# Low-rank attention plus top-two mixture of experts with a shared expert

A Trainium2 kernel in raw Bass, and a series of changes to it. Each change is traced through the code, then its result is given.

The kernel normalises tokens, applies attention over a low-rank projection, and adds a shared feed-forward block and top-two routed experts of fixed capacity. Each engine runs its own program inside one `nc.Block()`, and only semaphores order the engines. Statistics and `rstd` are formed in two groups given by `PASSES`, after which VectorE, Pool and ScalarE each normalise part of the tiles and PE transposes them. Operands are split into a rounded `_hi` part and a remainder `_lo`, so that PE sums three matmuls per product into one of eight PSUM banks. SyncE loads inputs and stores results, while Pool scatters rows into expert slots by indirect DMA.

## The inputs

The reference program's inputs, by name, type and shape:

~~~text
L0_attn_x: float32 [4, 512, 128]
L0_attn_U: float32 [128, 32]
L0_ffn_router_w: float32 [8, 128]
L0_ffn_rg: float32 [8, 128, 512]
L0_ffn_ru: float32 [8, 128, 512]
L0_ffn_rd: float32 [8, 512, 128]
L0_ffn_sg: float32 [128, 1024]
L0_ffn_su: float32 [128, 1024]
L0_ffn_sd: float32 [1024, 128]
~~~

## The kernel

This version passes the check below. Parts that the changes do not touch are left out, as marked.

~~~python
from contextlib import ExitStack
import concourse.bass as bass
from concourse import mybir
ALU = mybir.AluOpType
ACT = mybir.ActivationFunctionType
AX_X = mybir.AxisListType.X
F32 = mybir.dt.float32
F32R = mybir.dt.float32r
BF16 = mybir.dt.bfloat16
I32 = mybir.dt.int32
P = 128
LN_EPS = 1e-5
RMS_EPS = 1.1920928955078125e-07
CAP_FACTOR = 1.25
TOP_K = 2
def moe_attention_kernel(nc, x_in, U_in, rw_in, rg_in, ru_in, rd_in, sg_in, su_in, sd_in, out):
    B, S, D = x_in.shape
    R = U_in.shape[1]
    E, _, IR = rg_in.shape
    IS = sg_in.shape[1]
    assert D == P and S == 512 and R == 32 and TOP_K == 2
    T = B * S
    NT = T // P
    TG = S // P
    CAP = max(int(CAP_FACTOR * T / E), 1)
    CR = IR // P
    CS = IS // P
    NO_SLOT = E * CAP
    TAIL = CAP - 2 * P
    assert 0 < TAIL <= P and E <= 8
    PASSES = [(0,), (1, 2, 3)]
    pass_of = [i for i, gs in enumerate(PASSES) for _ in gs]
    assert len(pass_of) == B
    WARMING = 60
    EARLY = B - 1
    RW = D + 2
    XB = 5
    ON_DVE = [2, 3, 2, 2]
    ON_POOL = [1, 0, 1, 1]
    by_pool = [sum(ON_POOL[:g + 1]) for g in range(B)]
    WIDE = range(1, EARLY)
    NR = slice(3 * R, 3 * R + 4 * B)
    SPREAD = ()
    ORDER = [("block", b, c) for b in range(EARLY) for c in range(CS)]
# ... lines 45 to 50 left out
    FIRST = at["block", WIDE[0], 0]
    SPLIT = [q for q, (kind, i, _) in enumerate(ORDER) if kind == "expert" or i in WIDE]
    nth_split = {q: w for w, q in enumerate(SPLIT)}
    PARTS = 4
    LAG = 3
    JOBS = [("block", b) for b in WIDE] + [("expert", e) for e in range(E)]
    END = at["expert", E - 1, CR - 1]
    CLOSE = END + 2
    def down_step(q):
        return CLOSE if q == END else min(q + LAG, END + 1)
    def chunks_down(step):
        return [q for q in SPLIT if q != END and down_step(q) == step]
    def closing_chunk(job):
        kind, i = job
        return at[kind, i, (CS if kind == "block" else CR) - 1]
    def job_after(step):
        for n, job in enumerate(JOBS[:-1]):
            if down_step(closing_chunk(job)) + 1 == step:
                return n
        return None
    def width(q):
        return S if ORDER[q][0] == "block" else CAP
    DVE_WEIGHTS = 5
    DVE_DOWN_WEIGHTS = 4
    EW = 5
    RD = 4
    slots_dram = nc.dram_tensor("slots_dram", (E * CAP, RW), F32).ap()
    routed_dram = nc.dram_tensor("routed_dram", (2 * T, D), F32).ap()
# ... lines 79 to 81 left out
    with ExitStack() as ctx:
        def sb(name, shape, dt=F32):
            return ctx.enter_context(nc.sbuf_tensor(name, shape, dt))
        def sem(name):
            return ctx.enter_context(nc.semaphore(name))
        acc = sb("acc", [P, NT, D])
        row1 = sb("row1", [P, NT, RW + 1])
        row2 = sb("row2", [P, NT, RW])
# ... lines 90 to 92 left out
        xnT_lo = sb("xnT_lo", [P, T], F32R)
        ident = sb("ident", [P, P])
        fill = sb("fill", [P, RW])
        minus_ones = sb("minus_ones", [P, P])
# ... lines 97 to 114 left out
        half = sb("half", [P, 4 * B])
        rw_raw = sb("rw_raw", [E, D])
        U_raw = sb("U_raw", [P, R])
        UW_hi = sb("UW_hi", [P, 3 * R + E], F32R)
        UW_lo = sb("UW_lo", [P, 3 * R + E], F32R)
        U_hi, U_lo = [t[:, 0:3 * R].rearrange("p (j r) -> p j r", j=3) for t in (UW_hi, UW_lo)]
        rw_hi, rw_lo = [t[:, 3 * R:3 * R + E] for t in (UW_hi, UW_lo)]
        yL = sb("yL", [P, T], F32R)
        yR = sb("yR", [P, T], F32R)
        rden = sb("rden", [P, NT])
        stats = sb("stats", [P, NT, 6])
        mv = sb("mv", [P, NT, 2])
        ve = sb("ve", [P, 2, NT])
        minus_half = sb("minus_half", [P, 2, NT])
        rstd = sb("rstd", [P, 2, NT])
        nmr = sb("nmr", [P, NT])
        std = sb("std", [P, NT])
        rms = sb("rms", [P, NT])
        z = sb("z", [P, NT, E])
        z2 = sb("z2", [P, NT, E])
        key = sb("key", [P, NT, E])
        chosen = sb("chosen", [P, 2, NT, E])
        sel = sb("sel", [P, NT, E], BF16)
# ... lines 138 to 159 left out
        def weights_of(e):
            s = e % EW
            if s < 3:
                return ew_hi[:, s, :, :], ew_lo[:, s, :, :]
            return ew_more[:, s - 3, 0, :, :], ew_more[:, s - 3, 1, :, :]
        rd_raw = sb("rd_raw", [P, 2, CR, D])
        def down_weights_of(e):
            s = e % RD
            if s < 2:
                return rd_hi[:, s, :, :], rd_lo[:, s, :, :]
            return rd_more[:, s - 2, 0, :, :], rd_more[:, s - 2, 1, :, :]
# ... lines 171 to 184 left out
        with ExitStack() as room:
            probs = room.enter_context(nc.sbuf_tensor("probs", [P, 2, TG, S], F32))
            ysq = room.enter_context(nc.sbuf_tensor("ysq", [P, S], F32))
            norm_parts = room.enter_context(nc.sbuf_tensor("norm_parts", [P, S], F32R))
            lgT = room.enter_context(nc.sbuf_tensor("lgT", [P, S], F32))
        with ExitStack() as room:
            ew_more = room.enter_context(nc.sbuf_tensor("ew_more", [P, 2, 2, 2, IR], F32R))
            rd_more = room.enter_context(nc.sbuf_tensor("rd_more", [P, 2, 2, CR, D], F32R))
        with ExitStack() as room:
            routed = room.enter_context(nc.sbuf_tensor("routed", [P, 2, NT, D], F32))
        bank = [ctx.enter_context(nc.psum_tensor(f"bank{i}", [P, 512], F32)) for i in range(8)]
# ... lines 196 to 205 left out
        LR = slice(3 * R, 3 * R + E)
        FIRST_BANKS = [(0, 1), (2, 3), (4, 5), (6, 7), (1, 2), (1, 2), (3, 0), (1, 2)]
        assert len(FIRST_BANKS) == FIRST
        y_kept = turned_out
        BEGUN = 7
        AHEAD = 4
        def y_source(g):
            return y_kept if g == 2 else y_b[g]
        def gate_bank(q):
            return bank[FIRST_BANKS[q][0]] if q < FIRST else gate_b[(q - FIRST) % 2]
        def up_bank(q):
            return bank[FIRST_BANKS[q][1]] if q < FIRST else up_ring[(q - FIRST) % 3]
        rw_ps = bank[7][:, 2 * P:2 * P + E]
        assert 4 * E == P // B
        lg_ps = bank[0][:, :].rearrange("p (j g i) -> p j g i", j=TG, g=B)[:, :, :, 0:E]
        rank_cols = slice(NT * 2 * E, NT * 3 * E)
        rank_ps = bank[0][:, rank_cols].rearrange("p (e t) -> p e t", e=E)
        tot_ps = bank[0][:, NT * 3 * E:NT * 4 * E]
        x_in_s = [sem(f"x_loaded{g}") for g in range(B)]
        x_second_half = sem("x_second_half")
        rw_loaded, U_loaded = sem("rw_loaded"), sem("U_loaded")
        sw_loaded = [sem(f"sw_loaded{h}") for h in range(CS // 2)]
        sd_loaded = sem("sd_loaded")
# ... lines 229 to 236 left out
        row2_copied = sem("row2_copied")
        routed_zeroed = sem("routed_zeroed")
        out_written = sem("out_written")
        pool_step = sem("pool_step")
        ids_set, ident_set, consts = sem("ids_set"), sem("ident_set"), sem("consts")
        fill_set, fill_zeroed = sem("fill_set"), sem("fill_zeroed")
        ones_set, slot0_set = sem("ones_set"), sem("slot0_set")
        dve_step = sem("dve_step")
        ve_ready = sem("ve_ready")
        power_set = sem("power_set")
        rstd_ready, nmr_ready = sem("rstd_ready"), sem("nmr_ready")
        xn_ready = sem("xn_ready")
        xn_ready_act, xn_ready_pool = sem("xn_ready_act"), sem("xn_ready_pool")
        lgT_zeroed = sem("lgT_zeroed")
        rw_turned, rw_hi_s, rw_ready = sem("rw_turned"), sem("rw_hi_s"), sem("rw_ready")
        U_hi_s, U_ready = sem("U_hi_s"), sem("U_ready")
        xnT_turned, xnT_hi_s, xnT_ready = sem("xnT_turned"), sem("xnT_hi_s"), sem("xnT_ready")
        lgT_copied, lg_done = sem("lgT_copied"), sem("lg_done")
        y_kept_s = sem("y_kept_s")
# ... lines 256 to 279 left out
        def wait_expert_weights(engine, e):
            if e < DVE_WEIGHTS:
                engine.wait_ge(ew_split_dve, 2 * (e + 1))
            else:
                engine.wait_ge(ew_split_pool, e - DVE_WEIGHTS + 1)
        def wait_expert_down_weights(engine, e):
            if e < DVE_DOWN_WEIGHTS:
                engine.wait_ge(rd_split_dve, e + 1)
            else:
                engine.wait_ge(rd_split_pool, e - DVE_DOWN_WEIGHTS + 1)
        block = ctx.enter_context(nc.Block())
        @block.sync
        def _(sp):
            def load_expert_weights(e, s):
                sp.dma_start(ew_raw[:, s, 0, :], rg_in[e]).then_inc(ew_loaded[s], 16)
                sp.dma_start(ew_raw[:, s, 1, :], ru_in[e]).then_inc(ew_loaded[s], 16)
            def load_down(e, s):
                sp.dma_start(rd_raw[:, s, :, :], rd_in[e].rearrange("(c p) d -> p c d", p=P)
                             ).then_inc(rd_loaded[s], 16)
            def load_slots(e):
                s = e % XB
                rows = slots_dram[e * CAP:(e + 1) * CAP, :]
                sp.dma_start(xg[:, e % XB, 0:2, :], rows[0:2 * P, :].rearrange("(p r) d -> p r d", r=2)
                             ).then_inc(xg_loaded[s], 16)
                sp.dma_start(xg[0:TAIL, e % XB, 2, :], rows[2 * P:CAP, :]).then_inc(xg_loaded[s], 16)
            def load_x(g):
                sp.dma_start(acc[:, TG * g:TG * g + TG, :], x_v[g]).then_inc(x_in_s[g], 16)
            def load_shared(h, first, last):
                cols = slice(2 * P * first, 2 * P * last)
                sp.dma_start(sw_raw[:, 0, cols], sg_in[:, cols]).then_inc(sw_loaded[h], 16)
                sp.dma_start(sw_raw[:, 1, cols], su_in[:, cols]).then_inc(sw_loaded[h], 16)
            for i, loaded in ((0, x_in_s[0]), (2, x_second_half)):
                sp.dma_start(acc[:, i:i + 2, :], x_v[0][:, i:i + 2, :]).then_inc(loaded, 16)
            load_x(1)
            load_shared(0, 0, 1)
            for g in range(2, B):
                load_x(g)
            load_shared(1, 1, 2)
            sp.dma_start(rw_raw[:, :], rw_in).then_inc(rw_loaded, 16)
            sp.dma_start(U_raw[:, :], U_in).then_inc(U_loaded, 16)
            load_shared(2, 2, 3)
            load_shared(3, 3, 4)
            sp.wait_ge(fill_set, 1)
            sp.wait_ge(fill_zeroed, 1)
            sp.dma_start(slots_dram.rearrange("(p a) d -> p a d", p=P),
                         fill[:, :].rearrange("p (o d) -> p o d", o=1).to_broadcast([P, E * CAP // P, RW])
                         ).then_inc(slots_emptied, 16)
            sp.dma_start(sd[:, :, :], sd_in.rearrange("(c p) d -> p c d", p=P)).then_inc(sd_loaded, 16)
# ... lines 328 to 339 left out
            def next_expert_weights(e):
                wait_expert_weights(sp, e - 2)
                load_expert_weights(e, e % 2)
            def next_down(e):
                wait_expert_down_weights(sp, e - 2)
                load_down(e, e % 2)
            def next_slots(e):
                before = e - XB
                sp.wait_ge(eo_written[before % 2], 48 * (before // 2 + 1))
                load_slots(e)
            def load_routed(k):
                for g in range(B):
                    sp.dma_start(routed[:, k, TG * g:TG * g + TG, :].rearrange("p t d -> p (t d)"), routed_v[k, g]
                                 ).then_inc(routed_loaded[k][g], 16)
# ... lines 354 to 376 left out
            for g in range(B - 1):
                sp.wait_ge(summed, B + g + 1)
                sp.dma_start(out_v[g], acc[:, TG * g:TG * g + TG, :]).then_inc(out_written, 16)
            for h in range(2):
                sp.wait_ge(block_added, B + h)
                sp.dma_start(out_v[B - 1][:, 2 * h:2 * h + 2, :],
                             acc[:, TG * (B - 1) + 2 * h:TG * (B - 1) + 2 * h + 2, :]).then_inc(out_written, 16)
            sp.wait_ge(out_written, 16 * (B + 1))
        @block.gpsimd
        def _(pool):
            steps = [0]
            def after(ins):
                steps[0] += 1
                ins.then_inc(pool_step, 1)
                pool.wait_ge(pool_step, steps[0])
            G = nc.gpsimd
            G.iota(fill[:, 1:2].bitcast(I32), pattern=[[0, 1]], base=2 * T, channel_multiplier=0
# ... lines 394 to 398 left out
            after(G.memset(ones_f[:, :], 1.0))
            G.affine_select(out=ident[:, :], in_=ones_f[:, :], compare_op=ALU.is_equal,
                            fill=0.0, base=0, pattern=[[-1, P]], channel_multiplier=1).then_inc(ident_set, 1)
            G.affine_select(out=tri[:, :], in_=minus_ones[:, :], compare_op=ALU.is_ge,
                            fill=0.0, base=0, pattern=[[-1, P]], channel_multiplier=1)
            pool.wait_ge(ident_set, 1)
            rows = ident[:, NR].rearrange("p (i k) -> p i k", k=2)
            G.tensor_tensor(row_pairs[:, :], rows[:, :, 0], rows[:, :, 1], ALU.add)
            los = ident[:, NR].rearrange("p (i k) -> p i k", k=4)
            after(G.tensor_tensor(lo_rows[:, :], los[:, :, 1], los[:, :, 2], ALU.add))
            after(G.tensor_tensor(lo_pairs[:, :], lo_rows[:, 0:2], lo_rows[:, 2:4], ALU.add))
            after(G.tensor_tensor(minus_lo[:, :], lo_pairs[:, 0:1], lo_pairs[:, 1:2], ALU.add))
            G.tensor_scalar(minus_lo[:, :], minus_lo[:, :], -1.0, None, ALU.mult)
            G.affine_select(out=seg[:, :].rearrange("p (e t) -> p e t", e=E),
                            in_=ones_f[:, 0:E * NT].rearrange("p (e t) -> p e t", e=E),
                            compare_op=ALU.is_gt, fill=0.0, base=0,
                            pattern=[[0, E], [1, NT]], channel_multiplier=0).then_inc(consts, 1)
            pool.wait_ge(consts, 1)
            G.memset(minus_half[:, :, :], -0.5).then_inc(power_set, 1)
            pool.wait_ge(power_set, 1)
            G.memset(xg[TAIL:P, :, 2, :], 0.0).then_inc(xg_padded, 1)
            pool.wait_ge(xg_padded, 1)
            G.memset(lgT[:, :], 0.0).then_inc(lgT_zeroed, 1)
            def split_shared(i):
                cols = slice(2 * P * i, 2 * P * (i + 1))
                pool.wait_ge(sw_hi_s, i + 1)
                G.tensor_tensor(sw_lo[:, :, cols], sw_raw[:, :, cols], sw_hi[:, :, cols].bitcast(F32),
                                ALU.subtract).then_inc(sw_ready, 1)
            def normalize(g):
                t = TG * g + ON_DVE[g]
                pool.wait_ge(rstd_ready, pass_of[g] + 1)
                G.tensor_scalar(xn[:, t, :], acc[:, t, :], mv[:, t, 0:1], rstd[:, 0, t:t + 1],
                                ALU.subtract, ALU.mult).then_inc(xn_ready_pool, 1)
            def rstd_of(gs):
                ts = slice(TG * gs[0], TG * (gs[-1] + 1))
                pool.wait_ge(ve_ready, pass_of[gs[0]] + 1)
                G.tensor_tensor(rstd[:, :, ts], ve[:, :, ts], minus_half[:, :, ts], ALU.pow).then_inc(rstd_ready, 1)
            rstd_of(PASSES[0])
            normalize(0)
            split_shared(0)
            split_shared(1)
            rstd_of(PASSES[1])
            pool.wait_ge(U_hi_s, 1)
            for j in range(3):
                last = G.tensor_tensor(U_lo[:, j, :], U_raw[:, :], U_hi[:, j, :].bitcast(F32), ALU.subtract)
            last.then_inc(U_ready, 1)
            pool.wait_ge(sw_ready_dve, 1)
            normalize(2)
            normalize(3)
            after(G.tensor_tensor(std[:, :], ve[:, 0, :], rstd[:, 0, :], ALU.mult))
            G.tensor_tensor(rms[:, :], std[:, :], rstd[:, 1, :], ALU.mult).then_inc(rms_ready, 1)
            split_shared(3)
            def route_places():
                pool.wait_ge(later_ready, 1)
                after(G.tensor_scalar(later_i[:, :], later[:, :], float(T), None, ALU.mult))
                G.tensor_tensor(row1[:, :, 1].bitcast(I32), place_i[:, 0, :], later_i[:, :], ALU.add)
                after(G.tensor_tensor(row2[:, :, 1].bitcast(I32), place_i[:, 1, :], later_i[:, :], ALU.subtract))
            def route_gap():
                pool.wait_ge(m2_ready, 1)
                after(G.tensor_tensor(gap[:, :], m2[:, :], m1[:, :], ALU.subtract))
                G.tensor_scalar(gap[:, :], gap[:, :], -87.5, None, ALU.max).then_inc(e2_asked, 1)
            def route_weights():
                pool.wait_ge(e2_ready, 1)
                after(G.tensor_scalar(row1[:, :, 0], th[:, :], -0.5, 0.5, ALU.mult, ALU.add))
                after(G.tensor_tensor(row2[:, :, 0], row1[:, :, 0], e2[:, :], ALU.mult))
            route_gap()
            pool.wait_ge(second_ready, 1)
            G.tensor_scalar(ends[:, :, :], experts[:, :, :], float(CAP), float(CAP), ALU.mult, ALU.add
                            ).then_inc(ends_ready, 1)
            route_places()
            route_weights()
            pool.wait_ge(slots_emptied, 16)
            pool.wait_ge(xn_ready, B)
            pool.wait_ge(xn_ready_act, B)
            pool.wait_ge(xn_ready_pool, by_pool[B - 1])
            pool.wait_ge(row2_copied, 16)
            pool.wait_ge(slots_ready, 1)
            for t in range(NT):
                for k, row in enumerate((row1, row2)):
# ... lines 478 to 480 left out
            def split_weights(e):
                pool.wait_ge(ew_hi_s, 2 * (e + 1))
                hi, lo = weights_of(e)
                G.tensor_tensor(lo, ew_raw[:, e % 2, :, :], hi.bitcast(F32), ALU.subtract).then_inc(ew_split_pool, 1)
            def split_down_weights(e):
                pool.wait_ge(rd_hi_s, e + 1)
                hi, lo = down_weights_of(e)
                G.tensor_tensor(lo, rd_raw[:, e % 2, :, :], hi.bitcast(F32), ALU.subtract).then_inc(rd_split_pool, 1)
            def write_routed(e):
                pool.wait_ge(eo_ready, e + 1)
                for r in range(3):
                    n = P if r < 2 else TAIL
                    G.indirect_dma_start(
                        routed_dram, bass.IndirectOffsetOnAxis(xg[0:n, e % XB, r, 1:2].bitcast(I32), 0),
                        eo[0:n, e % 2, r, :], None,
                        bounds_check=2 * T - 1, oob_is_err=False).then_inc(eo_written[e % 2], 16)
            pool.wait_ge(routed_zeroed, 16)
            for e in range(E):
                if e + EW < E:
                    split_weights(e + EW)
                write_routed(e)
                if e + RD < E:
                    split_down_weights(e + RD)
        @block.scalar
        def _(act):
            C = nc.scalar
            def normalize(g):
                act.wait_ge(nmr_ready, pass_of[g] + 1)
                for t in range(TG * g + ON_DVE[g] + ON_POOL[g], TG * g + TG):
                    last = C.activation(xn[:, t, :], acc[:, t, :], ACT.Identity, bias=nmr[:, t:t + 1],
                                        scale=rstd[:, 0, t:t + 1])
                last.then_inc(xn_ready_act, 1)
            def turned_hi(g):
                act.wait_ge(xnT_turned, g + 1)
                C.copy(xnT_hi[:, S * g:S * g + S], tokens_b[g][:, :]).then_inc(xnT_hi_s, 1)
            def y_hi(g):
                cols = slice(S * g, S * g + S)
                C.copy(yL[0:3 * R, cols], y_source(g)[0:3 * R, :])
                C.copy(yR[0:3 * R, cols], y_source(g)[0:3 * R, :]).then_inc(y_hi_s, 1)
            def keep_y():
                act.wait_ge(y_done, 3)
                C.copy(y_kept[0:3 * R, :], y_b[2][0:3 * R, :]).then_inc(y_kept_s, 1)
            def square_y(g):
                own, copy = slice(R * g, R * g + R), slice(R * min(g, 2), R * min(g, 2) + R)
                if g == 2:
                    act.wait_ge(y_kept_s, 1)
# ... lines 527 to 529 left out
            def copy_logits(g):
                act.wait_ge(y_done, g + 1)
                C.copy(lgT[R * g:R * g + E, :], y_b[g][LR, :]).then_inc(lgT_copied, 1)
            def n_hi():
                act.wait_ge(n_done, 1)
                C.copy(norm_parts[NR, :], norm_b[NR, :]).then_inc(nhi_ready, 1)
            def n_left(g):
                act.wait_ge(norm_split, 1)
                C.activation(yL[NR, S * g:S * g + S], norm_parts[NR, :].bitcast(F32), ACT.Identity,
                             bias=first_two[g][NR, :], scale=last_two[g][NR, :]).then_inc(yL_ready, 1)
            def first_n_right():
                C.activation(yR[NR, 0:S], norm_parts[NR, :].bitcast(F32), ACT.Identity,
                             bias=last_two[0][NR, :], scale=first_two[0][NR, :]).then_inc(first_yR, 1)
            def exps(b, js=range(TG)):
                for j in js:
                    t = TG * b + j
                    act.wait_ge(score_done, t + 1)
                    if j == 0 and b >= 2:
                        act.wait_ge(att_done, 2 * (b - 1))
                    C.activation(probs[:, b % 2, j, :], bank[j][:, :], ACT.Exp, scale=2.0
                                 ).then_inc(prob_ready, 1)
            def silu_chunk(q):
                act.wait_ge(gate_done, q + 1)
                if q >= 2:
                    act.wait_ge(hid_ready, q - 1)
                n = width(q)
                C.activation(silu[:, q % 2, 0:n], gate_bank(q)[:, 0:n], ACT.Silu).then_inc(silu_ready, 1)
# ... lines 557 to 562 left out
            def copy_out(job):
                q = closing_chunk(JOBS[job])
                act.wait_ge(parts_used, nth_split[q] + 1)
                act.wait_ge(turned, job)
                C.copy(turned_out[:, 0:width(q)], sums_b[:, 0:width(q)]).then_inc(out_copied, 1)
# ... lines 568 to 583 left out
            def slots_hi(e):
                act.wait_ge(xg_turned, e + 1)
                if e >= 2:
                    act.wait_ge(chunk_done, at["expert", e - 2, CR - 1] + 1)
                C.copy(xgT_hi[:, e % 2, :], turn_b[0][:, 0:CAP]).then_inc(xg_hi_s, 1)
            def round_shared(i):
                cols = slice(2 * P * i, 2 * P * (i + 1))
                act.wait_ge(sw_loaded[i], 32)
                C.copy(sw_hi[:, :, cols], sw_raw[:, :, cols]).then_inc(sw_hi_s, 1)
            normalize(0)
            round_shared(0)
            turned_hi(0)
            round_shared(1)
            act.wait_ge(U_loaded, 16)
            for j in range(3):
                last = C.copy(U_hi[:, j, :], U_raw[:, :])
            last.then_inc(U_hi_s, 1)
            act.wait_ge(rw_turned, 1)
            C.copy(rw_hi, rw_ps).then_inc(rw_hi_s, 1)
            round_shared(2)
            silu_chunk(0)
            normalize(1)
            silu_chunk(1)
            normalize(2)
            turned_hi(1)
            silu_chunk(2)
            normalize(3)
            silu_chunk(3)
            turned_hi(2)
            silu_chunk(4)
# ... lines 614 to 631 left out
            C.activation(e2[:, :], gap[:, :], ACT.Exp)
            C.activation(th[:, :], gap[:, :], ACT.Tanh, scale=0.5).then_inc(e2_ready, 1)
            n_left(0)
            first_n_right()
# ... lines 636 to 685 left out
        def _(dve):
            steps = [0]
            V = nc.vector
            def mark(ins):
                steps[0] += 1
                ins.then_inc(dve_step, 1)
            def settle():
                dve.wait_ge(dve_step, steps[0])
            def then(ins):
                mark(ins)
                settle()
            V.memset(fill[:, 0:1], 0.0)
            V.memset(fill[:, 2:RW], 0.0).then_inc(fill_zeroed, 1)
# ... lines 699 to 709 left out
            def stats_of(g):
                dve.wait_ge(x_in_s[g], 16)
                for t in range(TG * g, TG * g + TG):
                    if t == 2:
                        dve.wait_ge(x_second_half, 16)
                    last = V.bn_stats(stats[:, t, :], acc[:, t, :])
                mark(last)
            def variances_of(gs):
                settle()
                ts = slice(TG * gs[0], TG * (gs[-1] + 1))
                for t in range(ts.start, ts.stop):
                    last = V.bn_aggr(mv[:, t, :], stats[:, t, :])
                then(last)
                V.tensor_scalar(ve[:, 0, ts], mv[:, ts, 1], LN_EPS, None, ALU.add)
                V.tensor_scalar(ve[:, 1, ts], mv[:, ts, 1], 1.0 + RMS_EPS, LN_EPS * RMS_EPS, ALU.mult, ALU.add
                                ).then_inc(ve_ready, 1)
            def split_router():
                dve.wait_ge(rw_hi_s, 1)
                V.tensor_tensor(rw_lo, rw_ps, rw_hi.bitcast(F32), ALU.subtract).then_inc(rw_ready, 1)
            def shifts_of(gs):
                ts = slice(TG * gs[0], TG * (gs[-1] + 1))
                dve.wait_ge(rstd_ready, pass_of[gs[0]] + 1)
                V.scalar_tensor_tensor(out=nmr[:, ts], in0=mv[:, ts, 0], scalar=-1.0, in1=rstd[:, 0, ts],
                                       op0=ALU.mult, op1=ALU.mult).then_inc(nmr_ready, 1)
            def normalize(g):
                for t in range(TG * g, TG * g + ON_DVE[g]):
                    last = V.tensor_scalar(xn[:, t, :], acc[:, t, :], mv[:, t, 0:1], rstd[:, 0, t:t + 1],
                                           ALU.subtract, ALU.mult)
                last.then_inc(xn_ready, 1)
            def turned_lo(g):
                cols = slice(S * g, S * g + S)
                dve.wait_ge(xnT_hi_s, g + 1)
                V.tensor_tensor(xnT_lo[:, cols], tokens_b[g][:, :], xnT_hi[:, cols].bitcast(F32),
                                ALU.subtract).then_inc(xnT_ready, 1)
            def per_token(ap):
                return ap.rearrange("p (t o) -> p t o", o=1).to_broadcast([P, NT, E])
            ids = e_ids[:, :].rearrange("p (o e) -> p o e", o=1).to_broadcast([P, NT, E])
            def route_logits():
                dve.wait_ge(lg_done, 1)
                V.tensor_tensor(z[:, :, :].rearrange("p (g j) e -> p j g e", g=B),
                                lg_ps,
                                rms[:, :].rearrange("p (g j o) -> p j g o", g=B, o=1
                                                    ).to_broadcast([P, TG, B, E]), ALU.mult).then_inc(logits_read, 1)
                dve.wait_ge(logits_read, 1)
                mark(V.tensor_reduce(m1[:, :], z[:, :, :], AX_X, ALU.max))
            def route_first():
                settle()
                then(V.tensor_tensor(key[:, :, :], z[:, :, :], per_token(m1[:, :]), ALU.is_lt))
                then(V.scalar_tensor_tensor(out=z2[:, :, :], in0=key[:, :, :], scalar=float(E), in1=ids,
                                            op0=ALU.mult, op1=ALU.add))
                then(V.tensor_reduce(i1, z2[:, :, :], AX_X, ALU.min))
                mark(V.tensor_tensor(chosen[:, 0, :, :], ids, per_token(i1), ALU.is_equal))
            def route_next():
                settle()
                then(V.scalar_tensor_tensor(out=z2[:, :, :], in0=chosen[:, 0, :, :], scalar=-1e38, in1=z[:, :, :],
                                            op0=ALU.mult, op1=ALU.add))
                V.tensor_reduce(m2[:, :], z2[:, :, :], AX_X, ALU.max).then_inc(m2_ready, 1)
                dve.wait_ge(m2_ready, 1)
                mark(V.tensor_tensor(key[:, :, :], z2[:, :, :], per_token(m2[:, :]), ALU.is_lt))
            def route_second():
                settle()
                then(V.scalar_tensor_tensor(out=z2[:, :, :], in0=key[:, :, :], scalar=float(E), in1=ids,
                                            op0=ALU.mult, op1=ALU.add))
                V.tensor_reduce(i2, z2[:, :, :], AX_X, ALU.min).then_inc(second_ready, 1)
            def route_chosen():
                dve.wait_ge(second_ready, 1)
                then(V.tensor_tensor(chosen[:, 1, :, :], ids, per_token(i2), ALU.is_equal))
                V.tensor_tensor(sel[:, :, :], chosen[:, 0, :, :], chosen[:, 1, :, :], ALU.add
                                ).then_inc(sel_ready, 1)
            def route_order():
                V.tensor_tensor(later[:, :], i1, i2, ALU.is_gt).then_inc(later_ready, 1)
            def copy_last_logits():
                dve.wait_ge(lgT_zeroed, 1)
                dve.wait_ge(y_done, B)
                V.tensor_copy(lgT[R * (B - 1):R * (B - 1) + E, :], y_b[B - 1][LR, :]).then_inc(lgT_copied, 1)
            def route_slots():
                flat = lambda a: a.rearrange("p e t -> p (e t)")
                dve.wait_ge(rank_done, 1)
                then(V.tensor_tensor_scan(flat(incl[:, :, :]), seg[:, :], tot_ps, 0.0, ALU.mult, ALU.add))
                V.tensor_tensor(pos[:, :, :], incl[:, :, :], rank_ps, ALU.add).then_inc(pos_ready, 1)
                dve.wait_ge(pos_ready, 1)
                every = pos[:, :, :].rearrange("p e t -> p t e").rearrange("p (o t) e -> p o t e", o=1)
# ... lines 792 to 795 left out
                V.scalar_tensor_tensor(out=slot_i[:, :, :], in0=over[:, :, :], scalar=float(NO_SLOT),
                                       in1=slot_f[:, :, :], op0=ALU.mult, op1=ALU.max).then_inc(slots_ready, 1)
            def y_lo(g):
                cols = slice(S * g, S * g + S)
# ... lines 800 to 805 left out
            def n_lo():
                dve.wait_ge(nhi_ready, 1)
                V.scalar_tensor_tensor(out=norm_parts[NR, :], in0=norm_parts[NR, :].bitcast(F32),
                                       scalar=minus_lo[NR, 0:1], in1=norm_b[NR, :],
                                       op0=ALU.mult, op1=ALU.add).then_inc(norm_split, 1)
            def n_right(g):
                dve.wait_ge(norm_split, 1)
                V.tensor_scalar(yR[NR, S * g:S * g + S], norm_parts[NR, :].bitcast(F32),
                                first_two[g][NR, :], last_two[g][NR, :], ALU.mult, ALU.add
                                ).then_inc(y_ready, 1)
# ... lines 816 to 825 left out
            def mult_chunk(q):
                kind, i, c = ORDER[q]
                n, up = width(q), up_bank(q)
                dve.wait_ge(silu_ready, q + 1)
                dve.wait_ge(chunk_done, q + 1)
                hid = up[:, 0:n] if q in nth_split else hid_s[:, c, :]
                V.tensor_tensor(hid, up[:, 0:n], silu[:, q % 2, 0:n], ALU.mult).then_inc(hid_ready, 1)
            def split_lo(q):
                w, n = nth_split[q], width(q)
                dve.wait_ge(hid_hi_s, w + 1)
                V.tensor_tensor(hid_lo[:, w % PARTS, 0:n], up_bank(q)[:, 0:n],
                                hid_hi[:, w % PARTS, 0:n].bitcast(F32), ALU.subtract).then_inc(hid_split, 1)
            def split_weights(e, w):
                dve.wait_ge(ew_hi_s, 2 * e + w + 1)
                hi, lo = weights_of(e)
                V.tensor_tensor(lo[:, w, :], ew_raw[:, e % 2, w, :], hi[:, w, :].bitcast(F32), ALU.subtract
                                ).then_inc(ew_split_dve, 1)
            def split_down_weights(e):
                dve.wait_ge(rd_hi_s, e + 1)
                hi, lo = down_weights_of(e)
                V.tensor_tensor(lo, rd_raw[:, e % 2, :, :], hi.bitcast(F32), ALU.subtract).then_inc(rd_split_dve, 1)
            def slots_lo(e):
                dve.wait_ge(xg_hi_s, e + 1)
                V.tensor_tensor(xgT_lo[:, e % 2, :], turn_b[0][:, 0:CAP],
                                xgT_hi[:, e % 2, :].bitcast(F32), ALU.subtract).then_inc(xg_ready, 1)
            def block_sum(b):
# ... lines 852 to 854 left out
                else:
                    dve.wait_ge(turned, JOBS.index(("block", b)) + 1)
                    dve.wait_ge(att_added, 2 * (b + 1))
                    source = turn_b[1]
                a = acc[:, TG * b:TG * b + TG, :].rearrange("p t d -> p (t d)")
                V.tensor_tensor(a, source[:, :], a, ALU.add).then_inc(block_added, 1)
            def expert_out(e):
                dve.wait_ge(turned, JOBS.index(("expert", e)) + 1)
                if e >= 2:
                    dve.wait_ge(eo_written[e % 2], 48 * (e // 2))
                V.tensor_tensor(eo[:, e % 2, :, :], turn_b[1][:, 0:3 * D].rearrange("p (r d) -> p r d", r=3),
                                xg[:, e % XB, :, 0:1].to_broadcast([P, 3, D]), ALU.mult).then_inc(eo_ready, 1)
            def end_block_sum(h):
                dve.wait_ge(end_down, h + 1)
                t = TG * (B - 1) + 2 * h
                a = acc[:, t:t + 2, :].rearrange("p t d -> p (t d)")
                V.tensor_tensor(a, (turn_b[0], sums_b)[h][:, 0:2 * D], a, ALU.add).then_inc(block_added, 1)
            def add_routed(k, g):
                if g < B - 1:
                    dve.wait_ge(block_added, g + 1)
                dve.wait_ge(routed_loaded[k][g], 16)
                ts = slice(TG * g, TG * g + TG)
                V.tensor_tensor(acc[:, ts, :], routed[:, k, ts, :], acc[:, ts, :], ALU.add).then_inc(summed, 1)
            stats_of(0)
            variances_of(PASSES[0])
            shifts_of(PASSES[0])
            normalize(0)
            stats_of(1)
            stats_of(2)
            turned_lo(0)
            stats_of(3)
            variances_of(PASSES[1])
            split_router()
            shifts_of(PASSES[1])
            normalize(1)
            mult_chunk(0)
            third = slice(4 * P, 6 * P)
            dve.wait_ge(sw_hi_s, 3)
            V.tensor_tensor(sw_lo[:, :, third], sw_raw[:, :, third], sw_hi[:, :, third].bitcast(F32), ALU.subtract
                            ).then_inc(sw_ready_dve, 1)
            normalize(2)
            mult_chunk(1)
            normalize(3)
# ... lines 898 to 982 left out
        def _(pe):
            M = nc.tensor.matmul
            def parts(o, w_hi, w_lo, m_hi, m_lo):
                M(o, w_hi, m_hi, start=True, stop=False)
                M(o, w_hi, m_lo, start=False, stop=False)
                return M(o, w_lo, m_hi, start=False, stop=True)
            def warm(n):
                with pe.Fori(0, n, 5):
                    for _ in range(5):
                        M(bank[0][:, 0:P], ones_bf[:, :], ones_bf[:, :], start=True, stop=True)
            def turn(g):
                pe.wait_ge(xn_ready, g + 1)
                pe.wait_ge(xn_ready_act, g + 1)
                pe.wait_ge(xn_ready_pool, by_pool[g])
                if g == 1:
                    pe.wait_ge(silu_ready, 1)
                elif g == 2:
                    pe.wait_ge(hid_ready, 2)
                elif g == 3:
                    pe.wait_ge(xnT_ready, 2)
                for j in range(TG):
                    last = nc.tensor.transpose(tokens_b[g][:, P * j:P * j + P], xn[:, TG * g + j, :],
                                               ident[:, :])
                last.then_inc(xnT_turned, 1)
# ... lines 1007 to 1023 left out
            def norms():
                pe.wait_ge(ysq_ready, B)
                M(norm_b[NR, :], half[:, :], ysq[:, :], start=True, stop=True).then_inc(n_done, 1)
# ... lines 1027 to 1102 left out
            def first_chunk():
                w_hi, w_lo = sw_hi[:, :, 0:P], sw_lo[:, :, 0:P]
                m_hi, m_lo = xnT_hi[:, 0:S], xnT_lo[:, 0:S]
                gate, up = gate_bank(0)[:, :], up_bank(0)[:, :]
                pe.wait_ge(sw_hi_s, 1)
                pe.wait_ge(xnT_hi_s, 1)
                M(gate, w_hi[:, 0, :], m_hi, start=True, stop=False)
                M(up, w_hi[:, 1, :], m_hi, start=True, stop=False)
                pe.wait_ge(sw_ready, 1)
                M(gate, w_lo[:, 0, :], m_hi, start=False, stop=False)
                M(up, w_lo[:, 1, :], m_hi, start=False, stop=False)
                pe.wait_ge(xnT_ready, 1)
                M(gate, w_hi[:, 0, :], m_lo, start=False, stop=True).then_inc(gate_done, 1)
                M(up, w_hi[:, 1, :], m_lo, start=False, stop=True).then_inc(chunk_done, 1)
            def up_of_block(b, c, between=None):
                pe.wait_ge(xnT_ready, b + 1)
                last_part = None
                if b == 0 and c // 2 == 2:
                    pe.wait_ge(sw_hi_s, 3)
                    last_part = lambda: pe.wait_ge(sw_ready_dve, 1)
                elif b == 0:
                    pe.wait_ge(sw_ready, min(c // 2 + 1, 3))
                up_chunk(at["block", b, c], lambda m: sw_hi[:, m, P * c:P * c + P],
                         lambda m: sw_lo[:, m, P * c:P * c + P],
                         xnT_hi[:, S * b:S * b + S], xnT_lo[:, S * b:S * b + S], between, last_part)
# ... lines 1128 to 1149 left out
            def down_end_block():
# ... lines 1151 to 1154 left out
                down_tile(first[:, 0:D], 0, range(CS - 2))
                pe.wait_ge(out_copied, len(JOBS))
                down_tile(second[:, 0:D], 2, range(CS - 2))
                pe.wait_ge(hid_ready, at["block", b, CS - 1] + 1)
# ... lines 1159 to 1181 left out
            def turn_out(job):
# ... lines 1183 to 1191 left out
                for i in range(TG if JOBS[job][0] == "block" else 3):
                    last = nc.tensor.transpose(turn_b[1][:, P * i:P * i + P],
                                               turned_out[:, P * i:P * i + P], ident[:, :])
                last.then_inc(turned, 1)
            def turn_slots(e):
# ... lines 1197 to 1201 left out
                for r in range(3):
                    last = nc.tensor.transpose(turn_b[0][:, P * r:P * r + P], xg[:, e % XB, r, 2:RW], ident[:, :])
                last.then_inc(xg_turned, 1)
            def up_of_expert(e, c):
                wait_expert_weights(pe, e)
                pe.wait_ge(xg_ready, e + 1)
                hi, lo = weights_of(e)
                up_chunk(at["expert", e, c], lambda m: hi[:, m, P * c:P * c + P],
                         lambda m: lo[:, m, P * c:P * c + P], xgT_hi[:, e % 2, :], xgT_lo[:, e % 2, :])
            pe.wait_ge(ones_set, 1)
            warm(WARMING)
            pe.wait_ge(consts, 1)
            turn(0)
            warm(10)
            first_chunk()
            pe.wait_ge(rw_loaded, 16)
            nc.tensor.transpose(rw_ps, rw_raw[:, :], ident[0:E, 0:E]).then_inc(rw_turned, 1)
            up_of_block(0, 1)
            up_of_block(0, 2)
            up_of_block(0, 3)
            turn(1)
            up_of_block(0, 4)
            turn(2)
            pe.wait_ge(U_ready, 1)
            project(0)
            turn(3)
# ... lines 1228 to 1250 left out
            attend(3, 1)
            for q in range(FIRST, len(ORDER)):
                kind, i, c = ORDER[q]
                if kind == "block":
# ... lines 1255 to 1268 left out
_INS = ['L0_attn_x', 'L0_attn_U', 'L0_ffn_router_w', 'L0_ffn_rg', 'L0_ffn_ru', 'L0_ffn_rd',
        'L0_ffn_sg', 'L0_ffn_su', 'L0_ffn_sd']
_OUTS = [((4, 512, 128), 'float32')]
def kernel(**inputs):
# ... lines 1273 to 1278 left out
    for name in _INS:
        a = _np.ascontiguousarray(inputs[name])
        arrays[f"in_{name}_dram"] = a
        args.append(nc.dram_tensor(f"in_{name}_dram", a.shape, _mybir.dt.from_np(a.dtype), kind="ExternalInput").ap())
    for i, (shape, dtype) in enumerate(_OUTS):
        dt = _mybir.dt.from_np(_np.dtype(dtype))
        args.append(nc.dram_tensor(f"out_{i}_dram", shape, dt, kind="ExternalOutput").ap())
# ... lines 1286 to 1290 left out
~~~

## The check

Each version is built for the chip and then run in the instruction-level simulator with its race detector on. The run must end, and the outputs must be finite and agree with the reference within bounds. A version can fail by a data race (a PSUM bank conflict among them), a semaphore race, a deadlock, NaN or inf, wrong values, a read of memory that it has not written, or a refusal by the build. The simulator fills memory that was never written with NaN and refuses most reads of bytes that still belong to an earlier tile.

## Change 1, to the kernel above

~~~diff
--- before.py
+++ after.py
@@ -125,7 +125,10 @@
         stats = sb("stats", [P, NT, 6])
         mv = sb("mv", [P, NT, 2])
         ve = sb("ve", [P, 2, NT])
-        minus_half = sb("minus_half", [P, 2, NT])
+        root = sb("root", [P, 2, NT])
+        nw_a = sb("nw_a", [P, 2, NT])
+        nw_b = sb("nw_b", [P, 2, NT])
+        nw_c = sb("nw_c", [P, 2, NT])
         rstd = sb("rstd", [P, 2, NT])
         nmr = sb("nmr", [P, NT])
         std = sb("std", [P, NT])
@@ -243,7 +246,7 @@
         ones_set, slot0_set = sem("ones_set"), sem("slot0_set")
         dve_step = sem("dve_step")
         ve_ready = sem("ve_ready")
-        power_set = sem("power_set")
+        root_ready = sem("root_ready")
         rstd_ready, nmr_ready = sem("rstd_ready"), sem("nmr_ready")
         xn_ready = sem("xn_ready")
         xn_ready_act, xn_ready_pool = sem("xn_ready_act"), sem("xn_ready_pool")
@@ -414,8 +417,6 @@
                             compare_op=ALU.is_gt, fill=0.0, base=0,
                             pattern=[[0, E], [1, NT]], channel_multiplier=0).then_inc(consts, 1)
             pool.wait_ge(consts, 1)
-            G.memset(minus_half[:, :, :], -0.5).then_inc(power_set, 1)
-            pool.wait_ge(power_set, 1)
             G.memset(xg[TAIL:P, :, 2, :], 0.0).then_inc(xg_padded, 1)
             pool.wait_ge(xg_padded, 1)
             G.memset(lgT[:, :], 0.0).then_inc(lgT_zeroed, 1)
@@ -429,16 +430,11 @@
                 pool.wait_ge(rstd_ready, pass_of[g] + 1)
                 G.tensor_scalar(xn[:, t, :], acc[:, t, :], mv[:, t, 0:1], rstd[:, 0, t:t + 1],
                                 ALU.subtract, ALU.mult).then_inc(xn_ready_pool, 1)
-            def rstd_of(gs):
-                ts = slice(TG * gs[0], TG * (gs[-1] + 1))
-                pool.wait_ge(ve_ready, pass_of[gs[0]] + 1)
-                G.tensor_tensor(rstd[:, :, ts], ve[:, :, ts], minus_half[:, :, ts], ALU.pow).then_inc(rstd_ready, 1)
-            rstd_of(PASSES[0])
             normalize(0)
             split_shared(0)
             split_shared(1)
-            rstd_of(PASSES[1])
             pool.wait_ge(U_hi_s, 1)
+            pool.wait_ge(rstd_ready, len(PASSES))
             for j in range(3):
                 last = G.tensor_tensor(U_lo[:, j, :], U_raw[:, :], U_hi[:, j, :].bitcast(F32), ALU.subtract)
             last.then_inc(U_ready, 1)
@@ -504,6 +500,10 @@
         @block.scalar
         def _(act):
             C = nc.scalar
+            def root_of(gs):
+                ts = slice(TG * gs[0], TG * (gs[-1] + 1))
+                act.wait_ge(ve_ready, pass_of[gs[0]] + 1)
+                C.activation(root[:, :, ts], ve[:, :, ts], ACT.Sqrt, scale=0.25).then_inc(root_ready, 1)
             def normalize(g):
                 act.wait_ge(nmr_ready, pass_of[g] + 1)
                 for t in range(TG * g + ON_DVE[g] + ON_POOL[g], TG * g + TG):
@@ -590,6 +590,7 @@
                 cols = slice(2 * P * i, 2 * P * (i + 1))
                 act.wait_ge(sw_loaded[i], 32)
                 C.copy(sw_hi[:, :, cols], sw_raw[:, :, cols]).then_inc(sw_hi_s, 1)
+            root_of(PASSES[0])
             normalize(0)
             round_shared(0)
             turned_hi(0)
@@ -601,6 +602,7 @@
             act.wait_ge(rw_turned, 1)
             C.copy(rw_hi, rw_ps).then_inc(rw_hi_s, 1)
             round_shared(2)
+            root_of(PASSES[1])
             silu_chunk(0)
             normalize(1)
             silu_chunk(1)
@@ -726,9 +728,16 @@
             def split_router():
                 dve.wait_ge(rw_hi_s, 1)
                 V.tensor_tensor(rw_lo, rw_ps, rw_hi.bitcast(F32), ALU.subtract).then_inc(rw_ready, 1)
-            def shifts_of(gs):
+            def rstd_of(gs):
                 ts = slice(TG * gs[0], TG * (gs[-1] + 1))
-                dve.wait_ge(rstd_ready, pass_of[gs[0]] + 1)
+                n = pass_of[gs[0]] + 1
+                dve.wait_ge(root_ready, n)
+                then(V.reciprocal(nw_a[:, :, ts], root[:, :, ts]))
+                then(V.tensor_tensor(nw_b[:, :, ts], nw_a[:, :, ts], ve[:, :, ts], ALU.mult))
+                then(V.scalar_tensor_tensor(out=nw_c[:, :, ts], in0=nw_b[:, :, ts], scalar=0.25,
+                                            in1=root[:, :, ts], op0=ALU.mult, op1=ALU.add))
+                V.reciprocal(rstd[:, :, ts], nw_c[:, :, ts]).then_inc(rstd_ready, 1)
+                dve.wait_ge(rstd_ready, n)
                 V.scalar_tensor_tensor(out=nmr[:, ts], in0=mv[:, ts, 0], scalar=-1.0, in1=rstd[:, 0, ts],
                                        op0=ALU.mult, op1=ALU.mult).then_inc(nmr_ready, 1)
             def normalize(g):
@@ -877,7 +886,7 @@
                 V.tensor_tensor(acc[:, ts, :], routed[:, k, ts, :], acc[:, ts, :], ALU.add).then_inc(summed, 1)
             stats_of(0)
             variances_of(PASSES[0])
-            shifts_of(PASSES[0])
+            rstd_of(PASSES[0])
             normalize(0)
             stats_of(1)
             stats_of(2)
@@ -885,7 +894,7 @@
             stats_of(3)
             variances_of(PASSES[1])
             split_router()
-            shifts_of(PASSES[1])
+            rstd_of(PASSES[1])
             normalize(1)
             mult_chunk(0)
             third = slice(4 * P, 6 * P)
~~~

The change moves the computation of `rstd` from a power on Pool to a ScalarE square root refined by reciprocals and a correction step on VectorE. Two things are to be checked: whether `root_of(PASSES[1])`, at its place in the ScalarE stream, can run without a circle of waits, and whether `rstd_of` yields `ve` to the power -1/2 with every intermediate complete before it is read.

Ahead of `root_of(PASSES[1])` ScalarE waits on loads, `ve_ready` 1, `nmr_ready` 1, `xnT_turned` 1 and `rw_turned` 1. `xnT_turned` comes from `turn(0)`, which needs `normalize(0)` from three engines. `rw_turned` comes after `first_chunk()`, which needs `sw_hi_s`, `xnT_hi_s`, `sw_ready` and `xnT_ready` at 1. VectorE gives `xnT_ready` in `turned_lo(0)` and goes on to `variances_of(PASSES[1])`, which raises `ve_ready` to 2; its earlier `rstd_of(PASSES[0])` needs from another engine only `root_ready` 1. Pool gives `sw_ready` before its new wait for `rstd_ready` 2, which VectorE raises behind `split_router()`, whose `rw_hi_s` ScalarE gives ahead of the second root. None of these needs the second root, so no circle closes.

With s for the square root of `ve`, `scale=0.25` makes `root` s/2. Then `nw_a` is 2/s, `nw_b` is 2·ve/s, and `nw_c` is ve/(2s) + s/2, a Newton step towards s. Its reciprocal is `rstd`. All three intermediates stand in `then`, which waits on `dve_step`. `root_ready` follows ScalarE's own wait on `ve_ready`, so `ve` is complete too. `nmr` reads `rstd` behind `dve.wait_ge(rstd_ready, n)`.

Verdict: it passes the check.

Result: the version passed the check.

## Change 2, on top of change 1

~~~diff
--- before.py
+++ after.py
@@ -1220,6 +1220,8 @@
             pe.wait_ge(ones_set, 1)
             warm(WARMING)
             pe.wait_ge(consts, 1)
+            pe.wait_ge(rw_loaded, 16)
+            nc.tensor.transpose(rw_ps, rw_raw[:, :], ident[0:E, 0:E]).then_inc(rw_turned, 1)
             turn(0)
             warm(10)
             first_chunk()
~~~

The change adds a transpose of `rw_raw` into `rw_ps` ahead of `turn(0)` and keeps the one after `first_chunk()`, each incrementing `rw_turned`. Two things are to be checked: whether the later write of `rw_ps` is ordered against the reads by the `rw_hi` copy and `split_router`, and whether `turn(0)` and `first_chunk()` leave alone the `rw_ps` bytes that those readers use.

PE now raises `rw_turned` twice, before `turn(0)` and after `first_chunk()`. ScalarE's `act.wait_ge(rw_turned, 1)` is met by the first, so `C.copy(rw_hi, rw_ps)` may read bank 7 while PE is still before the second. Up to the second transpose PE waits for `ones_set`, `consts`, `normalize(0)`, `sw_hi_s`, `xnT_hi_s`, `sw_ready` and `xnT_ready` at 1, and `rw_loaded`. The latest ScalarE op among these is `turned_hi(0)`. Behind it in the ScalarE stream come `round_shared(1)`, three `U_hi` copies and then the `rw_hi` copy. Nothing orders that read before PE's second write of `rw_ps`.

`first_chunk()` writes banks 0 and 1, since `FIRST_BANKS[0]` is `(0, 1)`; `turn(0)` writes `tokens_b[0]`. Wherever that lies, the second transpose itself writes bank 7.

Writing equal values does not help: the Trainium skill's page "PSUM — Partial Sum Buffer" says that two engines on one bank and quadrant at the same time collide, and that the read can return wrong data. `split_router` is exposed likewise, but it waits for `rw_hi_s`, so the ScalarE copy meets the write first.

Verdict: it fails with a data race.

Result: the version failed with a data race.

~~~text
PsumBankConflict: PSUM bank conflict (core 0): PE WRITE(bank7) and the earlier Activation READ(bank7) both use PSUM bank 7, partitions 0-31, and nothing orders them: the earlier instruction is Activation instruction #9 and engine PE is only synchronized with Activation instructions through #4. Two engines may not access one 2048-byte PSUM bank within the same 32-partition quadrant at the same time, reads included and whether or not their bytes overlap (here partitions 0-127 on Activation and 0-127 on PE): the bank is one single-ported RAM per partition and the hardware does not arbitrate. On trn2 the NEFF runs to completion and NRT reports TRAINIUM_NC_ERROR_TYPE_PSUM_COLLISION (NRT_EXEC_COMPLETED_WITH_ERR, code 1004), a colliding read can return corrupted data and a colliding Activation or DVE write is mostly dropped; measured for every pairing of a PE write, an Activation read or write and a DVE read or write in one block, clean across quadrants and across banks. Order the two with a semaphore wait, or put them on different banks. (neuron-cc's scheduler fences such pairs, in a pass concourse does not run; Tile serializes the accesses to each PSUM bank.)
[cut]
~~~

## Change 3, on top of change 1

~~~diff
--- before.py
+++ after.py
@@ -590,6 +590,8 @@
                 cols = slice(2 * P * i, 2 * P * (i + 1))
                 act.wait_ge(sw_loaded[i], 32)
                 C.copy(sw_hi[:, :, cols], sw_raw[:, :, cols]).then_inc(sw_hi_s, 1)
+            act.dma_start(acc[:, 2:TG, :], x_v[0][:, 2:TG, :]).then_inc(x_second_half, 16)
+            act.dma_start(rw_raw[:, :], rw_in).then_inc(rw_loaded, 16)
             root_of(PASSES[0])
             normalize(0)
             round_shared(0)
~~~

The change issues loads of `acc[:, 2:TG, :]` and `rw_raw` from the ScalarE queue, in addition to the SyncE loads of the same data with the same semaphores. Two things are to be checked: whether the two transfers into each buffer are ordered against each other, and whether a wait for 16 on `x_second_half` or `rw_loaded` means that no write of that buffer is still outstanding.

SyncE's loop already loads `acc[:, 2:4, :]` from `x_v[0]` with `x_second_half`. ScalarE's stream now opens with the same transfer on its own queue. Neither engine waits for `x_second_half` before issuing, so two writes of the same `acc` bytes can be in flight together. Separate queues give no order; the Trainium skill's page "DMA: Bandwidth & Descriptors" leaves only a waited completion semaphore for that. The two writes race.

Each transfer spans 128 partitions, so each of 16 engines adds 1 and the semaphore ends at 32. `stats_of(0)` waits for 16. Eight engines that finish both copies reach 16 while the other eight, with 64 partitions, have landed nothing. `bn_stats` can then read unwritten bytes, so equal source data does not excuse the race.

`rw_raw` holds a second fault. `assert 4 * E == P // B` makes `E` 8, so each copy uses 8 engines and its sequencer posts the other 8 at once. Two copies show 16 on `rw_loaded` with no row landed. SyncE issues its `rw_raw` load well behind its `acc` load, so `acc` is met first.

Verdict: it fails with a data race.

Result: the version failed with a data race.

~~~text
RaceCondition: Single-core race (core 0)
WRITE(acc) without proper synchronization with prior op WRITE(acc) that updates x_second_half to 16, but this WRITE only waited on x_second_half >= 0. Both are SDMA packets (numbered per (queue, engine) ring, over the whole run, in the order their producers registered them): prior is packets on HWDGE queue of Activation (qActDynamicHW) engines 0,1,2,3,4,5,6,7,8,9,10,11,12,13,14,15 (#0 on engine 0); current is packets on HWDGE queue of SP (qSPDynamicHW) engines 0,1,2,3,4,5,6,7,8,9,10,11,12,13,14,15 (#1 on engine 0): different DMA queues, and nothing but a waited semaphore orders packets across  [cut]
[cut]
~~~
